# Start-up rebuilt around PE transposes, with earlier layer norm for later chunks and spread-out FFN input transposes

A Trainium2 kernel in raw Bass for eight cores, reviewed for correctness before it was run.

## The reference

~~~python
import numpy as np
import jax
import jax.numpy as jnp
def _softmax(x, axis=-1):
    return jax.nn.softmax(x, axis=axis)
def _gelu(x):
    return jax.nn.gelu(x, approximate=True)
def _silu(x):
    return jax.nn.silu(x)
def _sigmoid(x):
    return jax.nn.sigmoid(x)
def _layernorm(x, axis=-1, eps=1e-5):
    m = jnp.mean(x, axis=axis, keepdims=True)
    v = jnp.var(x, axis=axis, keepdims=True)
    return (x - m) / jnp.sqrt(v + eps)
def _scatter_add(tgt, idx, src, axis=0):
    return tgt.at[idx].add(src)
def _segment_sum(src, seg, n):
    return jax.ops.segment_sum(src, seg, n)
kernel_name = 'mk_seq_preln_d1_jaxref_2048_bbcdf7'
def setup_inputs(seed: int = 0):
    np.random.seed(seed)
    _w = jnp.asarray
    def _L0_attn_setup():
        import jax, jax.numpy as jnp
        import numpy as np
        N_HEAD = 16
        N_KV_HEAD = 4
        HEAD_DIM = 128
        N_EMBD = 2048
        ROPE_BASE = 100000.0
        EPS = 1e-06
        MASK_VAL = -10000.0
        def _rope_tables(t, dtype):
            half = HEAD_DIM // 2
            inv_freq = 1.0 / ROPE_BASE ** (jnp.arange(half, dtype=jnp.float32) / half)
            freqs = jnp.arange(t, dtype=jnp.float32)[:, None] * inv_freq[None, :]
            return (jnp.cos(freqs).astype(dtype), jnp.sin(freqs).astype(dtype))
        def _apply_rope(x, cos, sin):
            x1, x2 = jnp.split(x, 2, axis=-1)
            c = cos[None, :, None, :]
            s = sin[None, :, None, :]
            return jnp.concatenate([x1 * c + x2 * s, -x1 * s + x2 * c], axis=-1)
        def _rms_norm(x):
            return x * jax.lax.rsqrt(jnp.mean(jnp.square(x), axis=-1, keepdims=True) + EPS)
        key = jax.random.key(seed)
        ks = jax.random.split(key, 5)
        b, t = (2, 2048)
        std = 0.02
        return {'x': jax.random.normal(ks[0], (b, t, N_EMBD), dtype=jnp.float32), 'wq': jax.random.normal(ks[1], (N_EMBD, N_HEAD * HEAD_DIM), dtype=jnp.float32) * std, 'wk': jax.random.normal(ks[2], (N_EMBD, N_KV_HEAD * HEAD_DIM), dtype=jnp.float32) * std, 'wv': jax.random.normal(ks[3], (N_EMBD, N_KV_HEAD * HEAD_DIM), dtype=jnp.float32) * std, 'wo': jax.random.normal(ks[4], (N_EMBD, N_EMBD), dtype=jnp.float32) * std}
    _L0_attn_in = _L0_attn_setup()
    def _L0_ffn_setup():
        import jax, jax.numpy as jnp
        import numpy as np
        DIM_IN = 2048
        DIM_HIDDEN = 8192
        key = jax.random.key(seed)
        k_x, k_g, k_u, k_d = jax.random.split(key, 4)
        s_in = 1.0 / np.sqrt(DIM_IN)
        s_hid = 1.0 / np.sqrt(DIM_HIDDEN)
        x = jax.random.normal(k_x, (4, 2048, DIM_IN), dtype=jnp.float32)
        w_gate = jax.random.uniform(k_g, (DIM_HIDDEN, DIM_IN), jnp.float32, -s_in, s_in)
        w_up = jax.random.uniform(k_u, (DIM_HIDDEN, DIM_IN), jnp.float32, -s_in, s_in)
        w_down = jax.random.uniform(k_d, (DIM_IN, DIM_HIDDEN), jnp.float32, -s_hid, s_hid)
        return {'x': x, 'w_gate': w_gate, 'w_up': w_up, 'w_down': w_down}
    _L0_ffn_in = _L0_ffn_setup()
    _d = {
        "L0_attn_x": _L0_attn_in["x"],
        "L0_attn_wq": _L0_attn_in["wq"],
        "L0_attn_wk": _L0_attn_in["wk"],
        "L0_attn_wv": _L0_attn_in["wv"],
        "L0_attn_wo": _L0_attn_in["wo"],
        "L0_ffn_w_gate": _L0_ffn_in["w_gate"],
        "L0_ffn_w_up": _L0_ffn_in["w_up"],
        "L0_ffn_w_down": _L0_ffn_in["w_down"],
    }
    _x0 = _d["L0_attn_x"]
    _d["L0_attn_x"] = jax.random.normal(jax.random.fold_in(jax.random.key(seed), 1), (4, 4096, 2048), dtype=_x0.dtype)
    del _x0
    return _d
def reference(L0_attn_x, L0_attn_wq, L0_attn_wk, L0_attn_wv, L0_attn_wo, L0_ffn_w_gate, L0_ffn_w_up, L0_ffn_w_down):
    def _L0_attn_ref(x, wq, wk, wv, wo):
        import jax, jax.numpy as jnp
        import numpy as np
        N_HEAD = 16
        N_KV_HEAD = 4
        HEAD_DIM = 128
        N_EMBD = 2048
        ROPE_BASE = 100000.0
        EPS = 1e-06
        MASK_VAL = -10000.0
        def _rope_tables(t, dtype):
            half = HEAD_DIM // 2
            inv_freq = 1.0 / ROPE_BASE ** (jnp.arange(half, dtype=jnp.float32) / half)
            freqs = jnp.arange(t, dtype=jnp.float32)[:, None] * inv_freq[None, :]
            return (jnp.cos(freqs).astype(dtype), jnp.sin(freqs).astype(dtype))
        def _apply_rope(x, cos, sin):
            x1, x2 = jnp.split(x, 2, axis=-1)
            c = cos[None, :, None, :]
            s = sin[None, :, None, :]
            return jnp.concatenate([x1 * c + x2 * s, -x1 * s + x2 * c], axis=-1)
        def _rms_norm(x):
            return x * jax.lax.rsqrt(jnp.mean(jnp.square(x), axis=-1, keepdims=True) + EPS)
        b, t, _ = x.shape
        group = N_HEAD // N_KV_HEAD
        q = (x @ wq).reshape(b, t, N_HEAD, HEAD_DIM)
        k = (x @ wk).reshape(b, t, N_KV_HEAD, HEAD_DIM)
        v = (x @ wv).reshape(b, t, N_KV_HEAD, HEAD_DIM)
        cos, sin = _rope_tables(t, x.dtype)
        q = _rms_norm(_apply_rope(q, cos, sin))
        k = _rms_norm(_apply_rope(k, cos, sin))
        k = jnp.repeat(k, group, axis=2)
        v = jnp.repeat(v, group, axis=2)
        scale = jax.lax.rsqrt(jnp.asarray(HEAD_DIM, dtype=q.dtype))
        scores = jnp.einsum('bqhd,bkhd->bhqk', q, k) * scale
        causal = jnp.tril(jnp.ones((t, t), dtype=bool))
        scores = jnp.where(causal[None, None, :, :], scores, jnp.asarray(MASK_VAL, scores.dtype))
        probs = jax.nn.softmax(scores.astype(jnp.float32), axis=-1).astype(scores.dtype)
        y = jnp.einsum('bhqk,bkhd->bqhd', probs, v).reshape(b, t, N_EMBD)
        return y @ wo
    def _L0_ffn_ref(x, w_gate, w_up, w_down):
        import jax, jax.numpy as jnp
        import numpy as np
        DIM_IN = 2048
        DIM_HIDDEN = 8192
        gate = jnp.einsum('bsd,hd->bsh', x, w_gate)
        up = jnp.einsum('bsd,hd->bsh', x, w_up)
        gated = jax.nn.silu(gate) * up
        return jnp.einsum('bsh,dh->bsd', gated, w_down)
    x = L0_attn_x
    x = x + _L0_attn_ref(_layernorm(x, axis=-1), L0_attn_wq, L0_attn_wk, L0_attn_wv, L0_attn_wo)
    x = x + _L0_ffn_ref(_layernorm(x, axis=-1), L0_ffn_w_gate, L0_ffn_w_up, L0_ffn_w_down)
    return x
~~~

## The kernel before

This version passed the check below.

Parts that the change does not touch are left out, as marked.

~~~python
import numpy as np
import ml_dtypes
from collections import deque
from contextlib import ExitStack
import concourse.bass as bass
import concourse.mybir as mybir
from concourse.bass_utils import run_bass_kernel_spmd
F32 = mybir.dt.float32
BF16 = mybir.dt.bfloat16
AF = mybir.ActivationFunctionType
ALU = mybir.AluOpType
BF = ml_dtypes.bfloat16
EPS_LN = 1e-5
EPS_RMS = 1e-6
ROPE_BASE = 100000.0
SCALE = float(np.float32(1.0) / np.sqrt(np.float32(128.0)))
B, T, D, NH, NKV, DH = 4, 4096, 2048, 16, 4, 8192
NS = 4
OWN = 512 * NS
DK = D // 128
HC = DH // 128
NCORE = 2 * B
NRING = 6
NXR = 3
WO_AT = (2, 8, 14, 20)
PE_MM = 0.2157
GAP = -1.0
def token_order(ct):
    own = np.concatenate([np.arange(128 * (2 * i + ct), 128 * (2 * i + ct) + 128)
                          for i in range(T // 256)])
    oth = np.concatenate([np.arange(128 * (2 * i + 1 - ct), 128 * (2 * i + 1 - ct) + 128)
                          for i in range(T // 256)])
    return own, oth
def units_dk(w, n):
    return np.ascontiguousarray(
        w.reshape(DK, 128, n, 128).transpose(2, 1, 0, 3).reshape(n, 128, 2048), np.float32)
def units_row(w, cols):
    k, n = w.shape
    v = w.reshape(k // 512, 4, 128, n // cols, cols)
    return np.ascontiguousarray(v.transpose(3, 0, 2, 1, 4).reshape(-1, 128, 4 * cols), np.float32)
def host_inputs(x, wq, wk, wv, wo, wg, wu, wd):
    f = lambda a: np.asarray(a, np.float32)
    shared = {
        "wq": units_dk(f(wq), NH),
        "wk": units_dk(f(wk), NKV),
        "wv": units_row(f(wv), 512),
        "wo": units_row(f(wo), 512),
        "wg": units_dk(f(wg).T, HC),
# ... lines 49 to 58 left out
    cst[:, 2] = np.where(np.arange(128) % 32 == 1, -1.0, 0.0)
    shared["cst"] = cst
    half = 64
    inv = (1.0 / (np.float32(ROPE_BASE) **
                  (np.arange(half, dtype=np.float32) / np.float32(half)))).astype(np.float32)
    freqs = np.arange(T, dtype=np.float32)[:, None] * inv[None, :]
    cosT = np.cos(freqs).astype(np.float32).T
    sinT = np.sin(freqs).astype(np.float32).T
    ctab = np.concatenate([cosT, cosT], 0)
    stab = np.concatenate([-sinT, sinT], 0)
    maps = []
    for c in range(NCORE):
        b, ct = c // 2, c % 2
        own, oth = token_order(ct)
        m = dict(shared)
        xb = f(x[b])
        rows = np.concatenate([np.concatenate([own[512 * j:512 * j + 512], oth[512 * j:512 * j + 512]])
                               for j in range(NS)])
        m["x"] = np.ascontiguousarray(xb[rows])
        m["tab"] = np.ascontiguousarray(np.stack(
            [np.concatenate([ctab[:, rows[512 * g:512 * g + 512]], stab[:, rows[512 * g:512 * g + 512]]], 1)
             for g in range(2 * NS)]))
        cb = np.zeros((128, 128 + 32 + 512 + 128 + 128), BF)
        cb[:, 0:128] = 1.0 / 128.0
        cb[:, 128:160] = 1.0
        for q in range(4):
            cb[:, 160 + 128 * q:288 + 128 * q] = sel[q]
        cb[:, 672:800] = tri
        cb[:, 800:928] = float(ct)
        m["cb"] = cb
        maps.append(m)
    return maps
class Queues:
    def __init__(self, nc, es):
        self.nc, self.es = nc, es
        self.sem, self.cnt = {}, {}
        self.lists = {e: [] for e in ("tensor", "scalar", "vector", "sync", "gpsimd")}
        self.met = {e: {} for e in self.lists}
    def new(self, *names):
        for n in names:
            self.sem[n] = self.es.enter_context(self.nc.semaphore(n))
            self.cnt[n] = 0
    def put(self, eng, fn, waits=(), sem=None, n=1):
        need = []
        for tok in waits:
            if tok is not None and self.met[eng].get(tok[0], 0) < tok[1]:
                self.met[eng][tok[0]] = tok[1]
                need.append(tok)
        self.lists[eng].append((need, fn, sem, n))
        if sem is None:
            return None
        self.cnt[sem] += n
        return (sem, self.cnt[sem])
    def emit(self, eng, e):
        for need, fn, sem, n in self.lists[eng]:
            for s, v in need:
                e.wait_ge(self.sem[s], v)
            ins = fn(e) if fn is not None else None
            if ins is not None and sem is not None:
                ins.then_inc(self.sem[sem], n)
def A(t, off, dims):
    return bass.AP(t, off, [list(d) for d in dims])
def build_program():
    nc = bass.Bass("TRN2", target_bir_lowering=False)
    dr = {}
    for name, shape, dt in [
        ("x", [T, D], F32), ("tab", [2 * NS, 128, 1024], F32),
        ("wq", [NH, 128, 2048], F32), ("wk", [NKV, 128, 2048], F32),
        ("wv", [4, 128, 2048], F32), ("wo", [16, 128, 2048], F32),
        ("wg", [HC, 128, 2048], F32), ("wu", [HC, 128, 2048], F32),
        ("wd", [HC, 128, 2048], F32),
        ("cst", [128, 4], F32), ("cb", [128, 928], BF16),
    ]:
        dr[name] = nc.dram_tensor(name, shape, dt, kind="ExternalInput").ap()
    out = nc.dram_tensor("out", [OWN, D], F32, kind="ExternalOutput").ap()
    scr_ln1 = nc.dram_tensor("scr_ln1", [T, D], BF16, kind="Internal").ap()
    scr_ln2 = nc.dram_tensor("scr_ln2", [OWN, D], BF16, kind="Internal").ap()
    scr_r = nc.dram_tensor("scr_r", [OWN, D], F32, kind="Internal").ap()
    es = ExitStack()
    with es:
        Q = Queues(nc, es)
        Q.new("pe", "act", "dve", "cst_d", "xn0_d", "xn1_d", "xn2_d", "tab_d")
        Q.new(*[f"w{i}_d" for i in range(NRING)])
        Q.new(*[f"wv{i}_d" for i in range(4)])
        Q.new(*[f"xt{i}_d" for i in range(2)])
        Q.new(*[f"xs{i}_d" for i in range(4)])
        Q.new(*[f"xs{i}_dg" for i in range(4)])
        Q.new(*[f"xr{i}_d" for i in range(NXR)])
        Q.new(*[f"xo{i}_d" for i in range(NXR)])
        Q.new(*[f"fr{i}_d" for i in range(8)])
        Q.new(*[f"fo{i}_d" for i in range(8)])
        def pe(fn, waits=(), sig=False):
            return Q.put("tensor", fn, waits, "pe" if sig else None)
        def act(fn, waits=()):
            return Q.put("scalar", fn, waits, "act")
        def dve(fn, waits=()):
            return Q.put("vector", fn, waits, "dve")
        def sp(fn, sem, waits=()):
            return Q.put("sync", fn, waits, sem, 16)
        def gp(fn, sem, waits=()):
            return Q.put("gpsimd", fn, waits, sem, 16)
        def sb(st, name, shape, dt):
            return st.enter_context(nc.sbuf_tensor(name, shape, dt))
        ps = es.enter_context(nc.psum_tensor("ps", [128, 4096], F32))
        cst = sb(es, "cst_s", [128, 4], F32)
        cb = sb(es, "cb_s", [128, 928], BF16)
        ring = [sb(es, f"ring{i}", [128, 2048], BF16) for i in range(NRING)]
        xT = [sb(es, "xT0", [128, DK * 512], BF16)]
        with ExitStack() as st:
            xs_xt = [sb(st, f"xs_xt{i}", [128, 2048], F32) for i in range(2)]
        xT.append(sb(es, "xT1", [128, DK * 512], BF16))
        xn = sb(es, "xn", [128, 2048], BF16)
        with ExitStack() as st:
            sil = sb(st, "sil", [128, 1024], F32)
        xr = [sb(es, f"xr{i}", [128, 512], F32) for i in range(NXR)]
        stt = [sb(es, f"stt{i}", [128, 24], F32) for i in range(2)]
        mv = [sb(es, f"mv{i}", [128, 4], F32) for i in range(2)]
        ones_r = cb[:, 0:128]
        ones32 = cb[:, 128:160]
        sel = [cb[:, 160 + 128 * q:288 + 128 * q] for q in range(4)]
        mask = [cb[:, 672:800], cb[:, 800:928]]
        eps_ln, eps_rms, mneg = cst[:, 0:1], cst[:, 1:2], cst[:, 2:3]
        kT, V = [], []
        s_att = ExitStack()
        def add_kv(c):
            kT.append(sb(s_att, f"kT{c}", [128, NKV * 1024], BF16))
            V.append(sb(s_att, f"V{c}", [128, 8 * 512], BF16))
        add_kv(0)
        add_kv(1)
        with ExitStack() as st:
            xT += [sb(st, f"xT{i}", [128, DK * 512], BF16) for i in (2, 3)]
        with ExitStack() as st:
            xs_k2 = [sb(st, f"xs_k2{i}", [128, 2048], F32) for i in range(2)]
        add_kv(2)
        with ExitStack() as st:
            qTx = [sb(st, f"qTx{i}", [128, 2048], BF16) for i in range(4)]
        with ExitStack() as st:
            xs_k3 = [sb(st, f"xs_k3{i}", [128, 2048], F32) for i in range(2)]
        add_kv(3)
        with ExitStack() as st:
            xs_qt = [sb(st, f"xs_qt{i}", [128, 2048], F32) for i in range(2)]
        qT = [sb(s_att, f"qT{i}", [128, 2048], BF16) for i in range(5)]
        yT = [sb(s_att, f"yT{i}", [128, 2048], BF16) for i in range(5)]
        with ExitStack() as st:
            yTx = [sb(st, f"yTx{i}", [128, 2048], BF16) for i in range(3)]
        with ExitStack() as st:
            xs_qc = sb(st, "xs_qc", [128, 2048], F32)
        qc = [sb(s_att, f"qc{i}", [128, 1024], F32) for i in range(2)]
        t2 = sb(s_att, "t2", [128, 1024], F32)
        sq = sb(s_att, "sq", [128, 1024], BF16)
        rstd = sb(s_att, "rstd", [128, 1024], F32)
        tab = sb(s_att, "tab_s", [128, 1024], F32)
        with ExitStack() as st:
            xs_pr = sb(st, "xs_pr", [128, 2048], F32)
        pr = [sb(s_att, f"pr{i}", [128, 1024], BF16) for i in range(4)]
        with ExitStack() as st:
            xn_y = sb(st, "xn_y", [128, 2048], BF16)
        yS = sb(s_att, "yS", [128, 1024], F32)
        rr = sb(s_att, "rr", [128, 256], F32)
        rmix = sb(s_att, "rmix", [128, 256], BF16)
        s_att.close()
        with ExitStack() as st:
            gated = sb(st, "gated", [128, HC * 1024], BF16)
            with ExitStack() as st2:
                xs_f = sb(st2, "xs_f", [128, 2048], F32)
            fr = [sb(st, f"fr{i}", [128, 512], F32) for i in range(5)]
        fr += xr
        def bank(b, n=1):
            return ps[:, 512 * b:512 * (b + n)]
        bfree = [[] for _ in range(8)]
        sp(lambda e: e.dma_start(out=cst[:, :], in_=dr["cst"]), "cst_d")
        t_cst = sp(lambda e: e.dma_start(out=cb[:, :], in_=dr["cb"]), "cst_d")
        W_K = [("wk", i) for i in range(4)]
        W_V = [("wv", i) for i in range(4)]
        W_Q = [("wq", i) for i in range(NH)]
        W_O = [("wo", i) for i in range(16)]
        stream = W_K + W_Q
        stream += W_O[0:4] + W_K[0:2] + W_O[4:8] + W_K[2:4] + W_O[8:12] + W_Q[0:2]
        stream += W_O[12:16] + W_V + W_Q[2:]
        stream += W_O[0:8] + W_K[0:2] + W_O[8:12] + W_K[2:4] + W_O[12:16] + W_V + W_Q
        stream += W_O
        for half in range(2):
            for i in range(HC):
                stream += [("wg", i), ("wu", i)]
                if half == 0 and i in WO_AT:
                    stream += W_O[4 * WO_AT.index(i):4 * WO_AT.index(i) + 4]
            stream += [("wd", i) for i in range(HC)]
        r_tok = {}
        r_pos = [0]
        def ring_load(k, waits=()):
            if k >= len(stream):
                return
            name, i = stream[k]
            s = k % NRING
            r_tok[k] = Q.put("gpsimd", lambda e: e.dma_start(out=ring[s][:, :], in_=dr[name][i]),
                             waits, f"w{s}_d", 16)
        def take(name):
            k = r_pos[0]
            r_pos[0] += 1
            assert stream[k][0] == name, (stream[k], name)
            return k, ring[k % NRING], r_tok[k]
        def give(k, tok):
            ring_load(k + NRING, [tok])
        ln_n = [0]
        stt_busy, mv_busy = [None, None], [None, None]
        xns = [xn, yT[4], xn_y]
        xn_busy = [None, None, None]
        xs_busy = {}
        def ln_load(queue, buf, sem, src, waits=()):
            return queue(lambda e: e.dma_start(out=buf[:, :], in_=src),
                         sem if queue is sp else sem + "g", list(waits) + [xs_busy.get(sem)])
        def ln_stats(buf, t_load):
            i = ln_n[0] % 2
            ln_n[0] += 1
            tk = None
            for q in range(4):
                tk = dve(lambda e, q=q: e.bn_stats(stt[i][:, 6 * q:6 * q + 6],
                                                   buf[:, 512 * q:512 * q + 512]), [t_load, stt_busy[i]])
                if q == 1:
                    yield None
            t_mv = dve(lambda e: e.bn_aggr(mv[i][:, 0:2], stt[i][:, :]), [tk, mv_busy[i]])
            stt_busy[i] = t_mv
            t_l = act(lambda e: e.activation(mv[i][:, 2:3], mv[i][:, 1:2], AF.Ln, bias=eps_ln),
                      [t_mv, t_cst])
            t_r = act(lambda e: e.activation(mv[i][:, 3:4], mv[i][:, 2:3], AF.Exp, scale=-0.5), [t_l])
            yield (i, t_mv, t_r)
        def ln_apply(buf, sem, st, nb):
            i, t_mv, t_r = st
            tk = dve(lambda e: e.tensor_scalar(xns[nb][:, :], buf[:, :], mv[i][:, 0:1], mv[i][:, 3:4],
                                               op0=ALU.subtract, op1=ALU.mult),
                     [t_mv, t_r, xn_busy[nb]])
            xs_busy[sem] = tk
            mv_busy[i] = tk
            return tk
        xt_free = [[], [], [], []]
        xt_tok = {}
        def transpose_rows(e, buf, i, src):
            return e.dma_start_transpose(A(xT[buf], 128 * i, [[DK * 512, 128], [512, DK], [1, 128]]), src)
        def xbuf(c, g):
            return 2 + g if c == 1 else g
        x_land = {}
        def ln1_tiles(tiles, bufs, queue, nxn):
            n = len(bufs)
            loads = {}
            def ld(k):
                c, g, i = tiles[k]
                r = 1024 * c + 512 * g + 128 * i
                buf, sem, w = bufs[k % n]
                loads[k] = ln_load(sp if k < n else queue, buf, sem, dr["x"][r:r + 128, :],
                                   w if k < n else [])
                x_land[tiles[k]] = loads[k]
            for k in range(min(n, len(tiles))):
                ld(k)
            yield
            for k, (c, g, i) in enumerate(tiles):
                buf, sem, w = bufs[k % n]
                st = None
                for st in ln_stats(buf, loads[k]):
                    yield
                nb = k % nxn
                tk = ln_apply(buf, sem, st, nb)
                xb = xbuf(c, g)
                xn_busy[nb] = sp(lambda e, xb=xb, i=i, nb=nb: transpose_rows(e, xb, i, xns[nb][:, :]),
                                 f"xn{nb}_d", [tk] + xt_free[xb])
                if i == 3:
                    xt_free[xb] = []
                    xt_tok[(c, g)] = [t for t in xn_busy if t is not None]
                if k + n < len(tiles):
                    ld(k + n)
                yield
        r_tok2 = {}
        def ln2_tiles(tiles, bufs):
            n = len(bufs)
            loads = {}
            def ld(k):
                t = tiles[k]
                buf, sem, w = bufs[k % n]
                loads[k] = ln_load(sp, buf, sem, scr_r[128 * t:128 * t + 128, :],
                                   (list(w) if k < n else []) + r_tok2[t])
            for k in range(min(n, len(tiles))):
                ld(k)
            yield
            for k, t in enumerate(tiles):
                buf, sem, w = bufs[k % n]
                st = None
                for st in ln_stats(buf, loads[k]):
                    yield
                tk = ln_apply(buf, sem, st, 0)
                xn_busy[0] = sp(lambda e, t=t: e.dma_start(
                    out=scr_ln2[128 * t:128 * t + 128, :], in_=xn[:, :]), "xn0_d", [tk])
# ... lines 349 to 354 left out
        f_n = [0]
        def fbank():
            b = fbanks[0][f_n[0] % len(fbanks[0])]
            f_n[0] += 1
            return b
        s_n = [0]
        s_busy = [None, None]
        def s_take():
            b = s_n[0] % 2
            s_n[0] += 1
# ... lines 365 to 392 left out
        rms_todo = deque()
        def group16(b, pairs, waits):
            tk = None
            for k, (lhsT, rhs, tw) in enumerate(pairs):
                tk = pe(lambda e, k=k, lhsT=lhsT, rhs=rhs: e.matmul(
                    bank(b), lhsT, rhs, start=(k == 0), stop=(k == 15)),
                    [tw] + (waits if k == 0 else []), sig=(k == 15))
                if k % 4 == 3:
                    yield tk
        def rope_pair(g, dest, note, qb, t_c):
            need_tab(g)
            q = qc[qb]
# ... lines 405 to 452 left out
        def proj_pair(units, xg, xtok, g, dest, note):
# ... lines 454 to 457 left out
            for h in range(2):
# ... lines 459 to 470 left out
                if h == 0 and rms_todo:
                    rms_item()
                    yield 0.45
            rope_pair(g, dest, note, qb, t_c)
            return t_mm
        def flush_rms():
            while rms_todo:
                rms_item()
                yield 0.45
        def k_pair(c, g, p, us):
            dest = (A(kT[c], 2 * p * 1024 + 512 * g, [[4096, 128], [1024, 2], [1, 512]]),
                    [[1024, 128], [512, 2], [1, 512]], [])
            def note(tk):
                kv_tok[("k", c, g, p)] = tk
            return (yield from proj_pair(us, xbuf(c, g), xt_tok[(c, g)], 2 * c + g, dest, note))
        def k_part(c, groups, p):
            us = [take("wk") for _ in range(2)]
            tm = None
            for g in groups:
                tm = yield from k_pair(c, g, p, us)
            for u, mm in zip(us, tm):
                give(u[0], mm)
        def v_group(c, g, us):
            mm = None
            xb = xbuf(c, g)
            for i in range(4):
                b = fbank()
                for mm in group16(b, [(xT[xb][:, 512 * dk + 128 * i:512 * dk + 128 * i + 128],
                                       us[dk // 4][1][:, 512 * (dk % 4):512 * (dk % 4) + 512],
                                       us[dk // 4][2]) for dk in range(16)],
                                  xt_tok[(c, g)] + bfree[b]):
                    yield 4 * PE_MM
                t_c = act(lambda e, b=b, i=i: e.activation(
                    V[c][:, 512 * (4 * g + i):512 * (4 * g + i) + 512], bank(b), AF.Copy), [mm])
                bfree[b] = [t_c]
                kv_tok[("v", c, g)] = t_c
                yield GAP
                if i == 0:
                    yield from flush_rms()
            xt_free[xb] = [mm]
            return mm
        def v_stage(c, groups):
            us = [take("wv") for _ in range(4)]
            mm = None
            for g in groups:
                mm = yield from v_group(c, g, us)
            for u in us:
                give(u[0], mm)
        q_tok = {}
        q_free = {}
        q_order = {12: 4, 13: 0, 14: 1, 15: 2}
        def qbuf(slot):
            if 4 <= slot < 8:
                return qTx[slot - 4]
            return qT[q_order.get(slot, slot % 4)]
        def q_ready(slot):
            if slot < 4:
                return q_first
            if slot < 8:
                return xt_free[3]
            if slot < 12:
                return [q_free[slot - 8]] if slot - 8 in q_free else None
# ... lines 533 to 559 left out
        y_free = {}
        y_wait = []
        xr_n = [0]
        xr_busy = [None] * NXR
# ... lines 564 to 635 left out
        def att_slot(j):
# ... lines 637 to 642 left out
            def score(s):
# ... lines 644 to 650 left out
                for h in range(2):
                    tk = pe(lambda e, h=h: e.matmul(
                        ps[:, o + 512 * h + n0:o + 512 * h + 512],
                        kT[c][:, 1024 * kv + 512 * g + 128 * i:1024 * kv + 512 * g + 128 * i + 128],
                        qbuf(slot)[:, 1024 * p + 512 * h + n0:1024 * p + 512 * h + 512],
                        start=True, stop=True),
                        [kv_tok[("k", c, g, kv // 2)], q_tok[(slot, p)], s_busy[sbuf]], sig=(h == 1))
                if p == 1 and n == nt - 1:
                    q_free[slot] = tk
                pb = s % 4
                dims = [[1024, 128], [512, 2], [1, w]]
                t_e = act(lambda e: e.activation(
                    A(pr[pb], n0, dims), A(ps, o + n0, [[4096, 128], [512, 2], [1, w]]),
                    AF.Exp, scale=SCALE), [tk, pr_busy[pb]])
                s_busy[sbuf] = t_e
                if m is not None:
                    md = [[1024, 128], [512, 2], [1, 128]]
                    t_e = dve(lambda e: e.tensor_mul(
                        A(pr[pb], n0, md), A(pr[pb], n0, md),
                        A(cb, 672 + 128 * m, [[928, 128], [0, 2], [1, 128]])), [t_e, t_cst])
                done[s] = t_e
                return w
            def values(s):
                kv, p, n, c, g, i, m = steps[s]
                n0 = 128 * i if m is not None else 0
                pb = s % 4
                tk = None
                for h in range(2):
                    tk = pe(lambda e, h=h: e.matmul(
                        ps[:, 2048 + 512 * h + n0:2048 + 512 * h + 512],
                        V[c][:, 512 * (4 * g + i) + 128 * kv:512 * (4 * g + i) + 128 * kv + 128],
                        pr[pb][:, 512 * h + n0:512 * h + 512],
                        start=(n == 0), stop=(n == nt - 1)),
                        [done[s], kv_tok[("v", c, g)]] + (bfree[4 + h] if n == 0 else []),
                        sig=(h == 1 and n == nt - 1))
                return tk
            def sums(s):
                tk = None
                for u in (s - 1, s):
                    kv, p, n, c, g, i, m = steps[u]
                    n0 = 128 * i if m is not None else 0
                    blocks = [(q, max(n0, 256 * (q % 2))) for q in range(4)]
                    blocks = [(q, a) for q, a in blocks if a < 256 * (q % 2) + 256]
# ... lines 694 to 716 left out
            def scale_y():
# ... lines 718 to 727 left out
                t_m = dve(lambda e: e.tensor_mul(ybuf(slot)[:, 1024 * p:1024 * p + 1024],
                                                 yS[:, :], ps[:, o:o + 1024]),
                          [tk, t_y] + ([y_free[y_after[slot]]] if slot in y_after else []) + y_wait)
                s_busy[sbuf] = t_m
                yS_busy[0] = t_m
# ... lines 733 to 768 left out
        bg = deque()
        def tick():
            while bg:
                try:
# ... lines 773 to 779 left out
        since = [0.0]
        def passed(c, every):
            dq_tick(c)
            since[0] += c
            while since[0] > every:
                since[0] -= every
                tick()
        def run(main, fill, ratio, every):
            debt = 0.0
            alive = True
            for cost in main:
# ... lines 791 to 796 left out
                while debt > 0 and alive:
                    try:
                        c = next(fill)
                    except StopIteration:
                        alive = False
                        break
                    if c is None or c == GAP:
                        break
                    debt -= c
                    passed(c, every)
            if alive:
                fbanks[0] = [7, 6, 5, 4]
                drain(fill, every)
                fbanks[0] = [7]
        def drain(fill, every):
            for c in fill:
                passed(max(c or 0.0, 0.0), every)
        def tick_until(done):
            while not done():
                assert bg
                tick()
        tiles = [(c, g, i) for c in range(2) for g in range(2) for i in range(4)]
        bg.append(ln1_tiles(tiles, [(xs_qt[0], "xs0_d", []), (xs_qt[1], "xs1_d", []),
                                    (xs_pr, "xs2_d", []), (xs_qc, "xs3_d", [])], gp, 3))
        tick()
        wv_u = []
        for q in range(4):
            tk = gp(lambda e, q=q: e.dma_start(out=yT[q][:, :], in_=dr["wv"][q]), f"wv{q}_d",
                    [x_land[(0, 0, 1)]])
            wv_u.append((None, yT[q], tk))
        groups = [(0, 0), (0, 1), (1, 0), (1, 1)]
        for n, (c, g) in enumerate(groups):
            tick_until(lambda: (c, g) in xt_tok)
            drain(v_group(c, g, wv_u), 1.2)
            if n == 1:
                for k in range(NRING):
                    ring_load(k)
        y_wait += xt_free[3]
        tick_until(lambda: not bg)
        pr_busy[:] = [xs_busy["xs2_d"]] * 4
        qc_busy[:] = [xs_busy["xs3_d"]] * 2
        yS_busy[0] = xn_busy[2]
        q_first = [xs_busy["xs0_d"], xs_busy["xs1_d"]]
        wk_u = [take("wk") for _ in range(4)]
        for c, g in groups:
            for p in range(2):
                def kp(c=c, g=g, p=p):
                    tm = yield from k_pair(c, g, p, wk_u[2 * p:2 * p + 2])
                    if (c, g) == (1, 1):
                        xt_free[3] = [tm[1]]
                        for u, mm in zip(wk_u[2 * p:2 * p + 2], tm):
                            give(u[0], mm)
                drain(kp(), 3.4)
        every_pair = [(g, p) for g in range(4) for p in range(2)]
        drain(q_pairs((0, 1), every_pair[0:2]), 3.4)
        def own_oth(c, groups):
            return [(c, g, i) for g in groups for i in range(4)]
        def stage(bufs, waits):
            return [(b, f"xs{i}_d", waits) for i, b in enumerate(bufs)]
        fbanks[0] = [7]
        def fill0():
            yield from q_pairs((0, 1), every_pair[2:], last=True)
            bg.append(ln1_tiles(own_oth(2, (0, 1)), stage(xs_k2, xt_free[2]), sp, 1))
        run(att_slot(0), fill0(), 3.0, 2.0)
        tick_until(lambda: not bg)
        def fill1():
            yield from wo_part(0, 0)
            yield from k_part(2, (0, 1), 0)
            yield from wo_part(0, 1)
            yield from k_part(2, (1, 0), 1)
            yield from wo_part(0, 2)
            yield from q_pairs((2,), every_pair[0:1])
            yield from wo_part(0, 3)
            yield from v_stage(2, (1, 0))
            yield from q_pairs((2,), every_pair[1:], last=True)
        def fill2():
            yield from wo_part(1, 0)
            yield from wo_part(1, 1)
            tick_until(lambda: (3, 1) in xt_tok)
            yield from k_part(3, (0, 1), 0)
            yield from wo_part(1, 2)
            yield from k_part(3, (1, 0), 1)
            yield from wo_part(1, 3)
            yield from v_stage(3, (1, 0))
            yield from q_pairs((3,), every_pair, last=True)
        run(att_slot(1), fill1(), 1.6, 4.0)
        bg.append(ln1_tiles(own_oth(3, (0, 1)), stage(xs_k3, [q_free[7]]), sp, 1))
        run(att_slot(2), fill2(), 0.95, 2.0)
        tick_until(lambda: not bg)
        y_wait += [("dve", Q.cnt["dve"]), ("pe", Q.cnt["pe"]), ("act", Q.cnt["act"])]
        def ffn_in(half, g):
            for i in range(4):
                t = 8 * half + 4 * g + i
                xt_tok[("f", half, g)] = sp(
                    lambda e, i=i, t=t: transpose_rows(e, g, i, scr_ln2[128 * t:128 * t + 128, :]),
                    f"xt{g}_d", [ln2_tok[t]] + xt_free[g])
            xt_free[g] = []
        def ln2_a():
            yield from ln2_tiles(list(range(8)),
                                 [(xs_xt[i], f"xs{i}_d", xt_free[1]) for i in range(2)])
            xt_free[1] = [xs_busy["xs0_d"], xs_busy["xs1_d"]]
            ffn_in(0, 0)
            ffn_in(0, 1)
            yield
        bg.append(ln2_a())
        def wo_all(j):
            for dg in range(4):
                yield from wo_part(j, dg)
        run(att_slot(3), wo_all(2), 0.25, 6.0)
        tick_until(lambda: not bg)
        att_end = [("pe", Q.cnt["pe"]), ("act", Q.cnt["act"]), ("dve", Q.cnt["dve"])]
        bg.append(ln2_tiles([8, 9, 10, 11], [(xs_f, "xs0_d", att_end)]))
        sil_busy, early_busy = [], []
        bset = [0]
        for b in range(2):
            for k in range(2):
                bfree[2 * b + k] = [s_busy[b]]
        fo_busy = [[] for _ in range(8)]
        fr_tok = {}
        def next_set():
            b0 = 4 * (bset[0] % 2)
            bset[0] += 1
            return b0
        def r_load(half, p, t):
            row = 1024 * half + 128 * t
            fr_tok[(half, p, t)] = sp(lambda e: e.dma_start(
                out=fr[t][:, :], in_=scr_r[row:row + 128, 512 * p:512 * p + 512]),
                f"fr{t}_d", fo_busy[t] + r_tok2[8 * half + t])
        for half in range(2):
            t_g = {}
            mm = None
            for i in range(HC):
# ... lines 929 to 952 left out
                sl[:] = [t_m]
                bfree[b0 + 2] = [t_m]
                bfree[b0 + 3] = [t_m]
                t_g[i] = t_m
                if half == 0 and i in WO_AT:
                    wo_whole(3, WO_AT.index(i), next_set())
                    if i == WO_AT[-1]:
                        sil_busy += xr_busy
                        bg.append(ln2_tiles([12, 13, 14, 15], [(xs_f, "xs0_d", [])]))
                if half == 0 and i > 2:
                    tick()
            tick_until(lambda: not bg)
            if half == 0:
                for b in range(5):
                    fo_busy[b] = [xs_busy["xs0_d"]]
            for b in range(5, 8):
                fo_busy[b] = fo_busy[b] + [t_g[HC - 1], xr_busy[b - 5]]
            xt_free[0] = [mm]
            xt_free[1] = [mm]
            for t in range(8):
                r_load(half, 0, t)
            if half == 0:
                ffn_in(1, 0)
                ffn_in(1, 1)
            for p in range(4):
                for u4 in range(16):
                    kd, ud, td = take("wd")
                    for t in range(8):
                        for d in range(4):
                            i = 4 * u4 + d
                            mm = pe(lambda e, t=t, d=d, i=i, ud=ud: e.matmul(
                                bank(t), gated[:, 1024 * i + 128 * t:1024 * i + 128 * t + 128],
                                ud[:, 512 * d:512 * d + 512], start=(i == 0), stop=(i == HC - 1)),
                                ([td, t_g[4 * u4 + 3]] + (bfree[t] if u4 == 0 else [])) if d == 0 else [],
                                sig=(d == 3 and (t == 7 or u4 == 15)))
                        if u4 == 15:
                            t_o = dve(lambda e, t=t: e.tensor_add(fr[t][:, :], bank(t), fr[t][:, :]),
                                      [mm, fr_tok[(half, p, t)]])
                            bfree[t] = [t_o]
                            row = 1024 * half + 128 * t
                            fo_busy[t] = [sp(lambda e, t=t, row=row, p=p: e.dma_start(
                                out=out[row:row + 128, 512 * p:512 * p + 512], in_=fr[t][:, :]),
                                f"fo{t}_d", [t_o])]
                    give(kd, mm)
                if p < 3:
                    for t in range(8):
                        r_load(half, p + 1, t)
            sil_busy += [fo_busy[b][0] for b in range(5, 8)]
        Q.put("sync", None, [(f"fo{b}_d", Q.cnt[f"fo{b}_d"]) for b in range(8)])
        with nc.Block() as blk:
            blk.tensor(lambda e: Q.emit("tensor", e))
            blk.scalar(lambda e: Q.emit("scalar", e))
            blk.vector(lambda e: Q.emit("vector", e))
            blk.sync(lambda e: Q.emit("sync", e))
            blk.gpsimd(lambda e: Q.emit("gpsimd", e))
    return nc
def place(c, res):
    own, _ = token_order(c % 2)
    return np.asarray(res["out"]), own, c // 2
def kernel(L0_attn_x, L0_attn_wq, L0_attn_wk, L0_attn_wv, L0_attn_wo,
           L0_ffn_w_gate, L0_ffn_w_up, L0_ffn_w_down):
# ... lines 1014 to 1023 left out
~~~

## The change

The start-up phase stops sending normalized rows through DMA transposes. Each 128-row tile is normalized, transposed on the PE through a bf16 view of PSUM and copied to `xT` by ScalarE. V tiles and K pairs are interleaved with this pipeline so that the PE has work early. For chunks 2 and 3 the non-own half is normalized earlier through freed buffers, the K order and weight stream are adapted, and the second FFN half's input transposes are spread over the down projection.

~~~diff
--- before.py
+++ after.py
@@ -22,8 +22,9 @@
 NCORE = 2 * B
 NRING = 6
 NXR = 3
 WO_AT = (2, 8, 14, 20)
+NCB = 128 + 32 + 512 + 3 * 128
 PE_MM = 0.2157
 GAP = -1.0
 def token_order(ct):
     own = np.concatenate([np.arange(128 * (2 * i + ct), 128 * (2 * i + ct) + 128)
@@ -77,15 +78,16 @@
         m["x"] = np.ascontiguousarray(xb[rows])
         m["tab"] = np.ascontiguousarray(np.stack(
             [np.concatenate([ctab[:, rows[512 * g:512 * g + 512]], stab[:, rows[512 * g:512 * g + 512]]], 1)
              for g in range(2 * NS)]))
-        cb = np.zeros((128, 128 + 32 + 512 + 128 + 128), BF)
+        cb = np.zeros((128, NCB), BF)
         cb[:, 0:128] = 1.0 / 128.0
         cb[:, 128:160] = 1.0
         for q in range(4):
             cb[:, 160 + 128 * q:288 + 128 * q] = sel[q]
         cb[:, 672:800] = tri
         cb[:, 800:928] = float(ct)
+        cb[:, 928:1056] = np.eye(128)
         m["cb"] = cb
         maps.append(m)
     return maps
 class Queues:
@@ -126,9 +128,9 @@
         ("wq", [NH, 128, 2048], F32), ("wk", [NKV, 128, 2048], F32),
         ("wv", [4, 128, 2048], F32), ("wo", [16, 128, 2048], F32),
         ("wg", [HC, 128, 2048], F32), ("wu", [HC, 128, 2048], F32),
         ("wd", [HC, 128, 2048], F32),
-        ("cst", [128, 4], F32), ("cb", [128, 928], BF16),
+        ("cst", [128, 4], F32), ("cb", [128, NCB], BF16),
     ]:
         dr[name] = nc.dram_tensor(name, shape, dt, kind="ExternalInput").ap()
     out = nc.dram_tensor("out", [OWN, D], F32, kind="ExternalOutput").ap()
     scr_ln1 = nc.dram_tensor("scr_ln1", [T, D], BF16, kind="Internal").ap()
@@ -136,9 +138,9 @@
     scr_r = nc.dram_tensor("scr_r", [OWN, D], F32, kind="Internal").ap()
     es = ExitStack()
     with es:
         Q = Queues(nc, es)
-        Q.new("pe", "act", "dve", "cst_d", "xn0_d", "xn1_d", "xn2_d", "tab_d")
+        Q.new("pe", "act", "dve", "cst_d", "xn0_d", "tab_d")
         Q.new(*[f"w{i}_d" for i in range(NRING)])
         Q.new(*[f"wv{i}_d" for i in range(4)])
         Q.new(*[f"xt{i}_d" for i in range(2)])
         Q.new(*[f"xs{i}_d" for i in range(4)])
@@ -158,11 +160,13 @@
         def gp(fn, sem, waits=()):
             return Q.put("gpsimd", fn, waits, sem, 16)
         def sb(st, name, shape, dt):
             return st.enter_context(nc.sbuf_tensor(name, shape, dt))
+        with ExitStack() as st:
+            psb = st.enter_context(nc.psum_tensor("psb", [128, 8192], BF16))
         ps = es.enter_context(nc.psum_tensor("ps", [128, 4096], F32))
         cst = sb(es, "cst_s", [128, 4], F32)
-        cb = sb(es, "cb_s", [128, 928], BF16)
+        cb = sb(es, "cb_s", [128, NCB], BF16)
         ring = [sb(es, f"ring{i}", [128, 2048], BF16) for i in range(NRING)]
         xT = [sb(es, "xT0", [128, DK * 512], BF16)]
         with ExitStack() as st:
             xs_xt = [sb(st, f"xs_xt{i}", [128, 2048], F32) for i in range(2)]
@@ -175,9 +179,9 @@
         mv = [sb(es, f"mv{i}", [128, 4], F32) for i in range(2)]
         ones_r = cb[:, 0:128]
         ones32 = cb[:, 128:160]
         sel = [cb[:, 160 + 128 * q:288 + 128 * q] for q in range(4)]
-        mask = [cb[:, 672:800], cb[:, 800:928]]
+        ident = cb[:, 928:1056]
         eps_ln, eps_rms, mneg = cst[:, 0:1], cst[:, 1:2], cst[:, 2:3]
         kT, V = [], []
         s_att = ExitStack()
         def add_kv(c):
@@ -196,14 +200,16 @@
             xs_k3 = [sb(st, f"xs_k3{i}", [128, 2048], F32) for i in range(2)]
         add_kv(3)
         with ExitStack() as st:
             xs_qt = [sb(st, f"xs_qt{i}", [128, 2048], F32) for i in range(2)]
-        qT = [sb(s_att, f"qT{i}", [128, 2048], BF16) for i in range(5)]
-        yT = [sb(s_att, f"yT{i}", [128, 2048], BF16) for i in range(5)]
+        qT = [sb(s_att, f"qT{i}", [128, 2048], BF16) for i in range(4)]
+        with ExitStack() as st:
+            xs_qy = sb(st, "xs_qy", [128, 2048], F32)
+        qT.append(sb(s_att, "qT4", [128, 2048], BF16))
+        yT4 = sb(s_att, "yT4", [128, 2048], BF16)
+        yT = [sb(s_att, f"yT{i}", [128, 2048], BF16) for i in range(4)] + [yT4]
         with ExitStack() as st:
             yTx = [sb(st, f"yTx{i}", [128, 2048], BF16) for i in range(3)]
-        with ExitStack() as st:
-            xs_qc = sb(st, "xs_qc", [128, 2048], F32)
         qc = [sb(s_att, f"qc{i}", [128, 1024], F32) for i in range(2)]
         t2 = sb(s_att, "t2", [128, 1024], F32)
         sq = sb(s_att, "sq", [128, 1024], BF16)
         rstd = sb(s_att, "rstd", [128, 1024], F32)
@@ -234,9 +240,10 @@
         W_O = [("wo", i) for i in range(16)]
         stream = W_K + W_Q
         stream += W_O[0:4] + W_K[0:2] + W_O[4:8] + W_K[2:4] + W_O[8:12] + W_Q[0:2]
         stream += W_O[12:16] + W_V + W_Q[2:]
-        stream += W_O[0:8] + W_K[0:2] + W_O[8:12] + W_K[2:4] + W_O[12:16] + W_V + W_Q
+        stream += W_O[0:4] + W_K[0:2] + W_O[4:8] + W_K[2:4] + W_O[8:12] + W_K[2:4]
+        stream += W_O[12:16] + W_V + W_Q
         stream += W_O
         for half in range(2):
             for i in range(HC):
                 stream += [("wg", i), ("wu", i)]
@@ -260,10 +267,10 @@
         def give(k, tok):
             ring_load(k + NRING, [tok])
         ln_n = [0]
         stt_busy, mv_busy = [None, None], [None, None]
-        xns = [xn, yT[4], xn_y]
-        xn_busy = [None, None, None]
+        xns = [xn, xn_y]
+        xn_busy = [None, None]
         xs_busy = {}
         def ln_load(queue, buf, sem, src, waits=()):
             return queue(lambda e: e.dma_start(out=buf[:, :], in_=src),
                          sem if queue is sp else sem + "g", list(waits) + [xs_busy.get(sem)])
@@ -295,35 +302,31 @@
         def transpose_rows(e, buf, i, src):
             return e.dma_start_transpose(A(xT[buf], 128 * i, [[DK * 512, 128], [512, DK], [1, 128]]), src)
         def xbuf(c, g):
             return 2 + g if c == 1 else g
-        x_land = {}
-        def ln1_tiles(tiles, bufs, queue, nxn):
+        def ln1_tiles(tiles, bufs):
             n = len(bufs)
             loads = {}
             def ld(k):
                 c, g, i = tiles[k]
                 r = 1024 * c + 512 * g + 128 * i
                 buf, sem, w = bufs[k % n]
-                loads[k] = ln_load(sp if k < n else queue, buf, sem, dr["x"][r:r + 128, :],
-                                   w if k < n else [])
-                x_land[tiles[k]] = loads[k]
+                loads[k] = ln_load(sp, buf, sem, dr["x"][r:r + 128, :], w if k < n else [])
             for k in range(min(n, len(tiles))):
                 ld(k)
             yield
             for k, (c, g, i) in enumerate(tiles):
                 buf, sem, w = bufs[k % n]
                 st = None
                 for st in ln_stats(buf, loads[k]):
                     yield
-                nb = k % nxn
-                tk = ln_apply(buf, sem, st, nb)
+                tk = ln_apply(buf, sem, st, 0)
                 xb = xbuf(c, g)
-                xn_busy[nb] = sp(lambda e, xb=xb, i=i, nb=nb: transpose_rows(e, xb, i, xns[nb][:, :]),
-                                 f"xn{nb}_d", [tk] + xt_free[xb])
+                xn_busy[0] = sp(lambda e, xb=xb, i=i: transpose_rows(e, xb, i, xn[:, :]),
+                                "xn0_d", [tk] + xt_free[xb])
                 if i == 3:
                     xt_free[xb] = []
-                    xt_tok[(c, g)] = [t for t in xn_busy if t is not None]
+                    xt_tok[(c, g)] = [xn_busy[0]]
                 if k + n < len(tiles):
                     ld(k + n)
                 yield
         r_tok2 = {}
@@ -489,26 +492,29 @@
             for g in groups:
                 tm = yield from k_pair(c, g, p, us)
             for u, mm in zip(us, tm):
                 give(u[0], mm)
+        def v_tile(c, g, i, us, tx):
+            mm = None
+            xb = xbuf(c, g)
+            b = fbank()
+            for mm in group16(b, [(xT[xb][:, 512 * dk + 128 * i:512 * dk + 128 * i + 128],
+                                   us[dk // 4][1][:, 512 * (dk % 4):512 * (dk % 4) + 512],
+                                   us[dk // 4][2]) for dk in range(16)], tx + bfree[b]):
+                yield 4 * PE_MM
+            t_c = act(lambda e: e.activation(
+                V[c][:, 512 * (4 * g + i):512 * (4 * g + i) + 512], bank(b), AF.Copy), [mm])
+            bfree[b] = [t_c]
+            kv_tok[("v", c, g)] = t_c
+            yield GAP
+            return mm
         def v_group(c, g, us):
             mm = None
-            xb = xbuf(c, g)
             for i in range(4):
-                b = fbank()
-                for mm in group16(b, [(xT[xb][:, 512 * dk + 128 * i:512 * dk + 128 * i + 128],
-                                       us[dk // 4][1][:, 512 * (dk % 4):512 * (dk % 4) + 512],
-                                       us[dk // 4][2]) for dk in range(16)],
-                                  xt_tok[(c, g)] + bfree[b]):
-                    yield 4 * PE_MM
-                t_c = act(lambda e, b=b, i=i: e.activation(
-                    V[c][:, 512 * (4 * g + i):512 * (4 * g + i) + 512], bank(b), AF.Copy), [mm])
-                bfree[b] = [t_c]
-                kv_tok[("v", c, g)] = t_c
-                yield GAP
+                mm = yield from v_tile(c, g, i, us, xt_tok[(c, g)])
                 if i == 0:
                     yield from flush_rms()
-            xt_free[xb] = [mm]
+            xt_free[xbuf(c, g)] = [mm]
             return mm
         def v_stage(c, groups):
             us = [take("wv") for _ in range(4)]
             mm = None
@@ -666,9 +672,9 @@
                 if m is not None:
                     md = [[1024, 128], [512, 2], [1, 128]]
                     t_e = dve(lambda e: e.tensor_mul(
                         A(pr[pb], n0, md), A(pr[pb], n0, md),
-                        A(cb, 672 + 128 * m, [[928, 128], [0, 2], [1, 128]])), [t_e, t_cst])
+                        A(cb, 672 + 128 * m, [[NCB, 128], [0, 2], [1, 128]])), [t_e, t_cst])
                 done[s] = t_e
                 return w
             def values(s):
                 kv, p, n, c, g, i, m = steps[s]
@@ -815,39 +821,81 @@
             while not done():
                 assert bg
                 tick()
         tiles = [(c, g, i) for c in range(2) for g in range(2) for i in range(4)]
-        bg.append(ln1_tiles(tiles, [(xs_qt[0], "xs0_d", []), (xs_qt[1], "xs1_d", []),
-                                    (xs_pr, "xs2_d", []), (xs_qc, "xs3_d", [])], gp, 3))
-        tick()
+        groups = [(0, 0), (0, 1), (1, 0), (1, 1)]
+        xs0 = [xs_qt[0], xs_qt[1], xs_pr, xs_qy]
+        x_tok = {}
+        n_tok = {}
+        def x_load(k):
+            c, g, i = tiles[k]
+            r = 1024 * c + 512 * g + 128 * i
+            x_tok[k] = ln_load(sp if k < 4 else gp, xs0[k % 4], f"xs{k % 4}_d", dr["x"][r:r + 128, :])
+        def norm(k):
+            st = None
+            for st in ln_stats(xs0[k % 4], x_tok[k]):
+                pass
+            n_tok[k] = ln_apply(xs0[k % 4], f"xs{k % 4}_d", st, k % 2)
+            if k + 4 < 16:
+                x_load(k + 4)
+        def turn(k):
+            c, g, i = tiles[k]
+            sbuf = s_take()
+            o = 2048 * sbuf
+            tk = None
+            for dk in range(16):
+                tk = pe(lambda e, dk=dk: e.transpose(
+                    psb[:, o + 128 * dk:o + 128 * dk + 128],
+                    xns[k % 2][:, 128 * dk:128 * dk + 128], ident),
+                    [n_tok[k], s_busy[sbuf], t_cst], sig=(dk == 15))
+            xn_busy[k % 2] = tk
+            t_c = act(lambda e: e.activation(
+                A(xT[xbuf(c, g)], 128 * i, [[DK * 512, 128], [512, DK], [1, 128]]),
+                A(psb, o, [[8192, 128], [128, DK], [1, 128]]), AF.Copy), [tk])
+            s_busy[sbuf] = t_c
+            xt_tok[(c, g)] = [t_c]
         wv_u = []
         for q in range(4):
-            tk = gp(lambda e, q=q: e.dma_start(out=yT[q][:, :], in_=dr["wv"][q]), f"wv{q}_d",
-                    [x_land[(0, 0, 1)]])
+            tk = gp(lambda e, q=q: e.dma_start(out=yT[q][:, :], in_=dr["wv"][q]), f"wv{q}_d")
             wv_u.append((None, yT[q], tk))
-        groups = [(0, 0), (0, 1), (1, 0), (1, 1)]
-        for n, (c, g) in enumerate(groups):
-            tick_until(lambda: (c, g) in xt_tok)
-            drain(v_group(c, g, wv_u), 1.2)
-            if n == 1:
-                for k in range(NRING):
-                    ring_load(k)
-        y_wait += xt_free[3]
-        tick_until(lambda: not bg)
+        for k in range(4):
+            x_load(k)
+        wk_u = []
+        k_todo = deque((n, p) for n in range(4) for p in range(2))
+        def keys():
+            n, p = k_todo.popleft()
+            c, g = groups[n]
+            tm = yield from k_pair(c, g, p, wk_u[2 * p:2 * p + 2])
+            if n == 3:
+                xt_free[3] = [tm[1]]
+                for u, mm in zip(wk_u[2 * p:2 * p + 2], tm):
+                    give(u[0], mm)
+        norm(0)
+        for k in range(17):
+            if k + 1 < 16:
+                norm(k + 1)
+            if k < 16:
+                turn(k)
+            if k == 1:
+                for m in range(4):
+                    ring_load(m)
+            if k == 11:
+                ring_load(4)
+                ring_load(5)
+            if k >= 1:
+                c, g, i = tiles[k - 1]
+                for m in v_tile(c, g, i, wv_u, xt_tok[(c, g)]):
+                    passed(max(m, 0.0), 1e9)
+            if k >= 5 and k % 2 == 1:
+                if not wk_u:
+                    wk_u = [take("wk") for _ in range(4)]
+                drain(keys(), 1e9)
+        y_wait += [("pe", Q.cnt["pe"])]
         pr_busy[:] = [xs_busy["xs2_d"]] * 4
-        qc_busy[:] = [xs_busy["xs3_d"]] * 2
-        yS_busy[0] = xn_busy[2]
+        yS_busy[0] = xn_busy[1]
         q_first = [xs_busy["xs0_d"], xs_busy["xs1_d"]]
-        wk_u = [take("wk") for _ in range(4)]
-        for c, g in groups:
-            for p in range(2):
-                def kp(c=c, g=g, p=p):
-                    tm = yield from k_pair(c, g, p, wk_u[2 * p:2 * p + 2])
-                    if (c, g) == (1, 1):
-                        xt_free[3] = [tm[1]]
-                        for u, mm in zip(wk_u[2 * p:2 * p + 2], tm):
-                            give(u[0], mm)
-                drain(kp(), 3.4)
+        while k_todo:
+            drain(keys(), 1e9)
         every_pair = [(g, p) for g in range(4) for p in range(2)]
         drain(q_pairs((0, 1), every_pair[0:2]), 3.4)
         def own_oth(c, groups):
             return [(c, g, i) for g in groups for i in range(4)]
@@ -855,43 +903,53 @@
             return [(b, f"xs{i}_d", waits) for i, b in enumerate(bufs)]
         fbanks[0] = [7]
         def fill0():
             yield from q_pairs((0, 1), every_pair[2:], last=True)
-            bg.append(ln1_tiles(own_oth(2, (0, 1)), stage(xs_k2, xt_free[2]), sp, 1))
-        run(att_slot(0), fill0(), 3.0, 2.0)
+            bg.append(ln1_tiles(own_oth(2, (0,)), stage(xs_k2, xt_free[2] + [xs_busy["xs0_d"]])))
+        bg.append(ln1_tiles(own_oth(2, (1,)), stage([xs_qy], [xs_busy["xs3_d"]])))
+        run(att_slot(0), fill0(), 2.5, 4.0)
         tick_until(lambda: not bg)
+        y_wait += [xs_busy["xs0_d"]]
         def fill1():
             yield from wo_part(0, 0)
-            yield from k_part(2, (0, 1), 0)
+            yield from k_part(2, (1, 0), 0)
             yield from wo_part(0, 1)
-            yield from k_part(2, (1, 0), 1)
+            yield from k_part(2, (0, 1), 1)
             yield from wo_part(0, 2)
             yield from q_pairs((2,), every_pair[0:1])
             yield from wo_part(0, 3)
             yield from v_stage(2, (1, 0))
+            while 5 not in q_free:
+                yield None
+            bg.append(ln1_tiles(own_oth(3, (1,)), stage(xs_k3[0:1], [q_free[5]])))
             yield from q_pairs((2,), every_pair[1:], last=True)
         def fill2():
             yield from wo_part(1, 0)
+            tick_until(lambda: (3, 0) in xt_tok)
+            yield from k_part(3, (1, 0), 0)
             yield from wo_part(1, 1)
-            tick_until(lambda: (3, 1) in xt_tok)
-            yield from k_part(3, (0, 1), 0)
+            yield from k_part(3, (0,), 1)
             yield from wo_part(1, 2)
-            yield from k_part(3, (1, 0), 1)
+            yield from k_part(3, (1,), 1)
             yield from wo_part(1, 3)
             yield from v_stage(3, (1, 0))
             yield from q_pairs((3,), every_pair, last=True)
-        run(att_slot(1), fill1(), 1.6, 4.0)
-        bg.append(ln1_tiles(own_oth(3, (0, 1)), stage(xs_k3, [q_free[7]]), sp, 1))
+        run(att_slot(1), fill1(), 1.6, 3.0)
+        tick_until(lambda: not bg)
+        bg.append(ln1_tiles(own_oth(3, (0,)), stage(xs_k3, [q_free[7], xs_busy["xs0_d"]])))
         run(att_slot(2), fill2(), 0.95, 2.0)
         tick_until(lambda: not bg)
         y_wait += [("dve", Q.cnt["dve"]), ("pe", Q.cnt["pe"]), ("act", Q.cnt["act"])]
+        def ffn_tile(half, g, i):
+            t = 8 * half + 4 * g + i
+            xt_tok[("f", half, g)] = sp(
+                lambda e: transpose_rows(e, g, i, scr_ln2[128 * t:128 * t + 128, :]),
+                f"xt{g}_d", [ln2_tok[t]] + xt_free[g])
+            if i == 3:
+                xt_free[g] = []
         def ffn_in(half, g):
             for i in range(4):
-                t = 8 * half + 4 * g + i
-                xt_tok[("f", half, g)] = sp(
-                    lambda e, i=i, t=t: transpose_rows(e, g, i, scr_ln2[128 * t:128 * t + 128, :]),
-                    f"xt{g}_d", [ln2_tok[t]] + xt_free[g])
-            xt_free[g] = []
+                ffn_tile(half, g, i)
         def ln2_a():
             yield from ln2_tiles(list(range(8)),
                                  [(xs_xt[i], f"xs{i}_d", xt_free[1]) for i in range(2)])
             xt_free[1] = [xs_busy["xs0_d"], xs_busy["xs1_d"]]
@@ -970,11 +1028,8 @@
             xt_free[0] = [mm]
             xt_free[1] = [mm]
             for t in range(8):
                 r_load(half, 0, t)
-            if half == 0:
-                ffn_in(1, 0)
-                ffn_in(1, 1)
             for p in range(4):
                 for u4 in range(16):
                     kd, ud, td = take("wd")
                     for t in range(8):
@@ -993,8 +1048,10 @@
                             fo_busy[t] = [sp(lambda e, t=t, row=row, p=p: e.dma_start(
                                 out=out[row:row + 128, 512 * p:512 * p + 512], in_=fr[t][:, :]),
                                 f"fo{t}_d", [t_o])]
                     give(kd, mm)
+                    if half == 0 and p == 1 and u4 % 2 == 1:
+                        ffn_tile(1, u4 // 8, u4 // 2 % 4)
                 if p < 3:
                     for t in range(8):
                         r_load(half, p + 1, t)
             sil_busy += [fo_busy[b][0] for b in range(5, 8)]
~~~

## The check

The check is the build for the chip, then a run in the instruction-level simulator with its race detector on. The run must end, and the outputs must be finite and agree with the reference within bounds. The ways it can end:

A. it passes
B. a data race: two accesses to the same memory (SBUF, PSUM or DRAM) that nothing orders, a PSUM bank conflict among them
C. a semaphore race: a wait that different increments can meet, or an increment or clear that is not ordered with a wait and can change what the wait sees
D. deadlock or hang: instructions wait on each other for ever, whether the build finds the cycle, the simulator stops, or the run times out
E. NaN or inf turns up in an output or on the way
F. wrong values: finite, but they differ from the reference by more than the check allows
G. a read of memory that was never written or still holds another tile's data, or an access out of bounds
H. the build refuses the kernel: no space, an operand or instruction that the hardware rules do not allow, or a check of the builder such as low-precision accumulation
I. the chip stops the program with an error

## The review, before the run

**PSUM view.** `psb` covers the same 16 KiB as `ps`. `o = 2048 * sbuf` in bf16 is 4096 bytes, so `turn` uses banks 0-1 or 2-3, the same pairs that scores take. Sixteen 256-byte transposes fill the pair, so the ScalarE copy reads only written bytes. Unit-step, even, aligned runs are the form that the Trainium skill's "PSUM — Partial Sum Buffer" says lands in place. The pair is guarded by `s_busy[sbuf]`, then set to `t_c`. Later fp32 groups begin with `start=True`.

**xn / xn_y.** `norm(k)` waits on `xn_busy[k % 2]`, the PE token of `turn(k-2)`. `turn` waits on `n_tok[k]` and on `t_cst`, which counts both constant DMAs and so covers `ident`. Afterwards `yS_busy[0] = xn_busy[1]` covers `turn(15)`.

**Staging buffers.** Loads k and k+4 share a buffer, and the second waits on `xs_busy`. `xs_qt` spans qT0-3 (`q_first` holds applies 12 and 13). `xs_pr` spans `pr` (`pr_busy`, apply 14). `xs_qy` spans qT4 and yT4. K work now overlaps the loads, but it uses `qc`, which no start-up buffer overlays any more.

**xT1, the doubtful reuse.** `v_tile` does not set `xt_free`, so the chunk 2 g=1 transposes wait only on `[tk]`. That apply waits on `xn_busy[0]`, the token of `turn(14)`. The last xT1 readers are `v_tile` 7 at k=8 and `keys` (1,1) at k=11, both earlier on the in-order PE. It is ordered.

**xT2 and xT3.** `xs_k2` still waits on `xt_free[2]` after `q_pairs(..., last=True)`. qTx waits on `xt_free[3] = [tm[1]]`, which follows every V read.

**kT2 / kT3 under xs_k2 / xs_k3.** K for g=1 now comes first, on the older token. Its `kT` writes are still emitted after every apply that reads the staging buffer, because `tick_until` precedes them. If rope writes on VectorE, a wait on its own previous result covers those applies. The earlier version leaned on the same order. V2 and V3 follow PE waits on the newer token.

**xs_k3[0] in fill1.** It covers qTx[0..1], slots 4 and 5. `q_free[5]` is the last score read, and the generator polls for it. Slots 6 and 7 are untouched. xT1 waits on `v_stage`'s `xt_free[1]`, after all chunk 2 K work.

**yT4.** `y_wait += [xs_busy["xs0_d"]]` comes before att_slot(1). This is safe if `ybuf` gives slots 0-3 the first four buffers, as the layout suggests.

**Semaphores.** `xs0_d` is reused for `xs_qy`, but each load follows the previous apply. `xn0_d` is serialized through `xn`. `xt{g}_d` gets four increments and is waited on at its total. Every token names something already emitted, so no cycle can form.

**Stream.** fill2 takes O4, K0-1, O4, K2-3, O4, K2-3, O4, V, Q, which matches. Start-up loads units 0-3 at k=1, takes them at k=5 and loads 4-5 at k=11. `give` supplies 6-9.

**Loops.** Six `keys` calls fall at k=5,7,...,15, each after its group's last `turn`; two remain. FFN tiles: odd `u4` gives (0,0..3), (1,0..3).

**Layout and numerics.** The copy writes `512*dk + 128*i + t`, the DMA transpose's layout. Multiplying by a bf16 identity is exact. The mask AP's row step became `NCB`.

**Space.** Attention tensors total 212784 bytes per partition, up 256. The Trainium skill's "SBUF — State Buffer" gives about 208 KiB usable (212992). With 32-byte padding this is about 212832. It fits, with little left for builder constants.

**Emission timing.** The ratio for slot 0 drops from 3.0 to 2.5, and a score needs its `q_tok` entry when emitted. A rough count puts the final q pair about 10 µs ahead, but the code that would wait is not shown.

Least trust: the SBUF margin, then the unseen `ybuf`, `q_pairs` and rope code that the new overlays rely on.

A 0.74, B 0.09, C 0.01, D 0.02, E 0.01, F 0.03, G 0.01, H 0.08, I 0.01

Forecast: A

## The result

The version passed the check. It also gave the right result on a Trainium2 chip.

## Why

The version passed the build, the simulator with its race detector, and gave the right result on the chip. No run with a wait left out is shown, so the slips below are reasoned from the code and not run.

**PSUM under two names.** `psb` and `ps` cover the same bytes. `turn` takes its pair with `s_take()` and offsets it by `o = 2048 * sbuf` bf16 elements, 4096 bytes, so it uses banks 0-1 or 2-3. The first transpose waits on `s_busy[sbuf]`, and `s_busy[sbuf] = t_c` makes the next user wait for the ScalarE copy. Dropping that assignment would leave the next user of the pair without a direct wait on that copy; transposes two trips later would still follow it, because their `n_tok` apply waits on an Exp that ScalarE runs after the copy. An offset of 1024 would let the two pairs overlap.

**xn and xn_y.** `norm(k)` applies into `xns[k % 2]` after waiting on `xn_busy[k % 2]`, which `turn(k-2)` set to its last transpose. The main loop calls `norm(k + 1)` before `turn(k)`, so two buffers are enough.

**xT1 for chunk 2.** `v_tile` leaves `xt_free` alone, so `[tk] + xt_free[xb]` adds nothing for this buffer. The order comes through `xn`: the first apply waits on `xn_busy[0]`, the PE token of `turn(14)`. The last start-up V read of group (0, 1) is at k=8 and its second K pair is at k=11. Both precede `turn(14)` on the in-order PE. Moving that K pair after k=14 would put its reads outside this token without any assertion failing.

**xs_qy under another semaphore.** At start-up `xs_qy` is tracked as `xs3_d`, but `stage([xs_qy], ...)` numbers by position and makes it `xs0_d`. The wait inside `ln_load` then names the apply of tile 12, while the buffer's last reader is the apply of tile 15. The explicit `[xs_busy["xs3_d"]]` closes this; without it nothing in the lines shown would keep the first chunk 2 load from overwriting tile 15's rows while they are read.

**xs_k3[0] in the second slot.** This buffer lies over `qTx[0]` and `qTx[1]`, which hold query slots 4 and 5. The fill polls `while 5 not in q_free` and passes `[q_free[5]]`. By then `v_stage(2, (1, 0))` has set `xt_free[1]`, after all chunk 2 K reads of xT1.

**kT2, V2, kT3, V3 over staging.** K now begins with the group normalized earlier, so its PE wait says nothing about the other group's applies. `tick_until` has all applies emitted before those writes. For V, the second K group has already made the PE wait on the newer token. For K, the ordering of the write depends on rope lines left out of the listing.

**Weight stream.** `take` asserts only the name. The third stage consumes O, K 0-1, O, K 2-3, O, K 2-3, O, V, Q in fours and pairs, which is how the new `stream` lines are written. Exchanging the two halves of `W_K` would pass the assertion and give wrong keys.

**FFN transposes.** Odd `u4` from 1 to 15 gives tiles (0, 0..3) and (1, 0..3). `xt_free[g]` is cleared only at `i == 3`, so each of the four transposes is given its wait, and `xt_tok` keeps the last token, the full count.

**Space.** The listed attention tensors total 212784 bytes per partition, up 256, and the build accepted them.

What stays unsettled is which waits are needed and which are redundant, and how `ybuf`, `q_pairs` and rope order their writes in the lines left out.

## On a chip

A simulator pass leaves open whether real PSUM takes bf16 transposes and later fp32 groups in the same banks as modelled: the Trainium skill's PSUM page says such transposes write in pairs and that accumulation bits persist, and the code uses unit-step even runs and `start=` on the first matmul of each group shown. Here the chip run gave the right result, though how the untimed overlaps behave over many runs is not shown.

## The review in hindsight

The forecast was right. The deciding step was xT1: "That apply waits on `xn_busy[0]`, the token of `turn(14)`", followed by counting the last readers at k=8 and k=11. This closed a reuse that has no explicit wait of its own. The checks of `psb` addresses, the weight stream and the `u4` arithmetic also hold by the printed code, and the total of 212784 bytes is correct.

One flaw is real but did not affect the result. "A rough count puts the final q pair about 10 µs ahead" gives a figure with no numbers behind it, so a reader cannot check it.

The `xs_qy` line, "each load follows the previous apply", is true but skips the interesting part. The buffer changes its tracking name from `xs3_d` to `xs0_d`, and in the lines shown only the explicit `[xs_busy["xs3_d"]]` ties the first new load to the old reader.

## What to carry to other kernels

When a change removes an explicit buffer-free token, find the last reader and follow the remaining waits until one passes it, counting trips on the in-order engine. When a staging buffer is tracked under a different semaphore name in a later phase, check that the first new load names the old phase's last reader. When two tensors alias PSUM, convert both offsets to bytes and banks and confirm that they share one busy token.
